# A change to a kernel

A Trainium2 kernel in Tile for eight cores. Each change is traced through the code before it is run; then its result is given, and at the end why.

## The inputs

From the reference program:

~~~python
kernel_name = 'mk_conv_attn_hybrid_d2_conv_nhwc768_r4_7c8586'
~~~

The reference program's inputs, by name, type and shape, before any split over the cores:

~~~text
x: bfloat16 [16, 16, 16, 192]
L0_conv_W1: bfloat16 [192, 192]
L0_conv_b1: bfloat16 [192]
L1_attn_ln_w: bfloat16 [192]
L1_attn_ln_b: bfloat16 [192]
L1_attn_W_hidden: bfloat16 [768, 192]
L1_attn_b_hidden: bfloat16 [768]
L1_attn_W_qk: bfloat16 [32, 192]
L1_attn_b_qk: bfloat16 [32]
L1_attn_gamma: bfloat16 [2, 32]
L1_attn_beta: bfloat16 [2, 32]
L1_attn_W_out: bfloat16 [192, 384]
L1_attn_b_out: bfloat16 [192]
L1_ffn_Wr: bfloat16 [8, 192]
L1_ffn_Wi: bfloat16 [8, 768, 192]
L1_ffn_bi: bfloat16 [8, 768]
L1_ffn_Wo: bfloat16 [8, 192, 768]
L1_ffn_bo: bfloat16 [8, 192]
~~~

## The kernel

This version passes the check below. Parts that the changes do not touch are left out, as marked.

~~~python
import ml_dtypes
import numpy as np
from concourse import mybir
F32 = mybir.dt.float32
BF = mybir.dt.bfloat16
U32 = mybir.dt.uint32
I32 = mybir.dt.int32
AF = mybir.ActivationFunctionType
OP = mybir.AluOpType
SHARD8 = ("core_a", "core_b", "hbm")
def input_shard_spec():
    return {
        "x": (SHARD8, None, None, None),
        "L1_ffn_Wi": (SHARD8, None, None),
        "L1_ffn_Wo": (SHARD8, None, None),
    }
def _dct_tables():
    k = np.arange(3)[:, None]
    i = np.arange(3)[None, :]
    c = np.cos(np.pi / 3 * (i + 0.5) * k) * np.where(k == 0, 1 / np.sqrt(3), np.sqrt(2 / 3))
    fwd = np.zeros((256, 324))
    inv = np.zeros((324, 256))
    for y in range(18):
        for x in range(18):
            tok = min(y, 15) * 16 + min(x, 15)
            for a in range(3):
                for b in range(3):
                    pos = (a * 3 + b) * 36 + (y // 3) * 6 + x // 3
                    w = c[a, y % 3] * c[b, x % 3]
                    fwd[tok, pos] += w
                    if y < 16 and x < 16:
                        inv[pos, tok] += w
    return fwd, inv
ORDER = """
A.gn_square B.gn_square A.gn_sum B.gn_sum A.gn_sum A.dct.0 A.gn_group B.gn_sum A.gn_group
B.dct.1 A.gn_rstd B.gn_group A.gn_rstd B.gn_group w_w1 w_w1 A.dct.1 A.gn_rstd
B.gn_rstd A.norm.0 B.dct.0 B.gn_rstd B.gn_rstd A.gn_shift A.norm.1 A.norm.1 w_hidden.0
A.norm.0 A.mix.0 A.mix.1 B.gn_shift B.norm.0 w_hidden.0 w_hidden.1 A.mix.0 B.norm.0
A.mix.1 A.idct.0 A.idct.1 B.norm.1 B.norm.1 A.stats.0 w_small A.stats.1 w_hidden.1
w_small A.stats.0 A.stats.1 B.mix.1 A.aggr w_small A.aggr B.mix.0 A.center
B.mix.1 w_wi_rest B.mix.0 w_wi_rest B.idct.0 A.aggr A.center A.diag B.idct.1
A.diag t_silu w_small A.aggr A.turn.0 B.stats.1 A.turn.1 A.turn.0 w_out
A.turn.1 w_out B.stats.0 w_wi_main A.qk w_small A.gates.1 B.stats.1 A.qk
B.aggr w_wi_main A.gates.1 A.values.0 B.stats.0 A.qk A.qk A.gates.0 w_wo.1
A.sim.0 B.aggr A.values.0 w_wo.0 A.residual_coef A.sim.1 B.aggr A.gates.0 gather
B.center B.center A.sim.1 A.values.1 A.sim.0 B.diag B.diag A.mixv.1 A.mixv.1
A.mixv.0 A.values.1 A.residual_coef w_wo.1 A.mixv.0 A.sim.0 B.turn.0 A.sim.1 B.turn.1
B.turn.0 A.mixv.0 w_wo.0 B.turn.1 A.attn_out.1 A.mixv.1 A.attn_out.1 B.aggr A.mixv.0
B.qk B.values.1 B.qk A.mixv.1 B.values.0 A.attn_out.1 gather B.qk B.qk
B.values.1 B.gates.1 B.gates.0 B.values.0 B.gates.1 A.attn_out.1 B.residual_coef A.residual_coef A.attn_out.1
B.gates.0 B.sim.1 B.sim.0 A.attn_out.0 B.residual_coef B.sim.0 A.attn_out.0 B.sim.0 w_router
B.sim.1 A.attn_out.0 A.attn_out.0 A.attn_out.1 B.mixv.0 A.turn2.0 A.turn2.1 B.mixv.0 A.turn2.0
A.attn_out.0 B.sim.1 A.turn2.1 B.residual_coef B.mixv.0 A.attn_out.0 B.mixv.1 B.attn_out.0 A.aggr2
A.aggr2 B.attn_out.0 t_gelu A.turn2.1 B.mixv.1 A.turn2.0 B.mixv.0 A.aggr2 A.center2
B.mixv.1 A.turn2.1 A.center2 B.attn_out.0 A.center2 B.attn_out.1 A.turn2.0 B.mixv.1 B.attn_out.0
A.diag2 w_router B.attn_out.1 B.attn_out.0 A.diag2 w_router A.turn2.0 A.turn2.0 A.turn2.1
B.attn_out.1 B.attn_out.1 B.attn_out.0 A.turn2.1 B.attn_out.1 w_bi w_bi A.h0 A.router
B.attn_out.1 A.h0 B.turn2.1 B.aggr2 A.router B.aggr2 B.turn2.0 A.h0 B.center2
B.turn2.1 B.turn2.1 A.router A.router B.turn2.1 A.router A.h0 B.aggr2 A.router
B.turn2.0 B.center2 B.diag2 B.diag2 B.turn2.0 B.turn2.0 A.router B.center2 B.turn2.0
A.router B.turn2.1 A.router A.h0 A.h0 B.turn2.1 A.h0 B.turn2.0 A.router
A.h0 B.router A.router B.router B.router B.router A.bo A.h0 gate
B.router B.h0 B.h0 A.o0 B.h0 A.bo A.bo B.h0 B.router
B.h0 B.router A.bo B.router B.router B.h0 B.h0 h1 A.o0
B.router B.router B.bo h1 h1 h1 A.bo B.bo A.o0
B.bo A.o0 B.o0 B.bo B.bo h1 B.o0 h1 h1
B.o0 B.o0
""".split()
ON_ACT = """
z0hi_0 z1hi_0 z1lo_0 lnf y0_0 y1_0 wut y0_1 nt1_0
wot1 yc1_1 nt1_1 rl1_0 wrt0 rl1_1 at1_1 rl0_1 f0_0
f1_0 dh1_0 ft0_0 ft1_0 f0_1 ft0_1 wht0 wht1
""".split()
def _pick(key, vec, act):
    (act if key in ON_ACT else vec)()
def _drive(nc, steps, order):
    for name in order:
        next(steps[name], None)
    for step in steps.values():
        for _ in step:
            pass
def kernel(tc, ins, outs):
    nc = tc.nc
    out = outs[0]
    bf = ml_dtypes.bfloat16
    fwd, inv = _dct_tables()
    fwd_t = fwd.reshape(128, 2, 324)
    inv_t = inv.reshape(3, 108, 128, 2).transpose(1, 0, 3, 2)
    inv_p = np.zeros((128, 3, 2, 128))
    inv_p[:108] = inv_t
    grp = np.zeros((128, 96), np.float32)
    grp[:96] = np.kron(np.eye(16), np.ones((6, 6)) / (6.0 * 256.0))
    ci_dram = nc.inline_tensor(np.eye(128).astype(bf), name="ci")
    ca = np.concatenate([fwd_t.reshape(128, 648).astype(bf), grp.view(bf)], axis=1)
    ca_dram = nc.inline_tensor(ca, name="ca")
    iota = np.tile(np.arange(8, dtype=np.float32)[None, :], (128, 1))
    cb = np.concatenate([inv_p.reshape(128, 768).astype(bf), iota.view(bf)], axis=1)
# ... lines 98 to 100 left out
    ) as hp:
        x_sb = cp.tile([128, 2, 2, 192], BF, name="x_sb")
        x_v = ins["x"][:, :, :, :].rearrange("i h w c -> i (h w c)").rearrange("i (p t c) -> p i t c", p=128, t=2)
        nc.sync.dma_start(out=x_sb[:], in_=x_v)
        ci = cp.tile([128, 128], BF, name="ci_sb")
        nc.scalar.dma_start(out=ci[:], in_=ci_dram[:, :])
        cat = cp.tile([128, 840], BF, name="ca_sb")
        nc.sync.dma_start(out=cat[:], in_=ca_dram[:, :])
        wi_n = cp.tile([128, 6, 192], BF, name="wi_n")
        nc.scalar.dma_start(out=wi_n[:], in_=ins["L1_ffn_Wi"][0].rearrange("(p b) h -> p b h", p=128))
        w1_n = cp.tile([96, 2, 192], BF, name="w1_n")
        nc.sync.dma_start(out=w1_n[:], in_=ins["L0_conv_W1"].rearrange("(p b) i -> p b i", p=96))
        wo_n = cp.tile([96, 2, 768], BF, name="wo_n")
        nc.scalar.dma_start(out=wo_n[:], in_=ins["L1_ffn_Wo"][0].rearrange("(b p) f -> p b f", p=96))
        wh_n = cp.tile([128, 6, 192], BF, name="wh_n")
        nc.sync.dma_start(out=wh_n[:], in_=ins["L1_attn_W_hidden"].rearrange("(p b) h -> p b h", p=128))
        cbt = cp.tile([128, 784], BF, name="cb_sb")
        nc.sync.dma_start(out=cbt[:], in_=cb_dram[:, :])
        w1t = cp.tile([97, 2, 192], BF, name="w1t")
        nc.gpsimd.dma_start(out=w1t[96:97, 1, :], in_=ins["L0_conv_b1"].rearrange("(a c) -> a c", a=1))
        wht = cp.tile([97, 2, 768], BF, name="wht")
        nc.gpsimd.dma_start(out=wht[96:97, 1, :], in_=ins["L1_attn_b_hidden"].rearrange("(a c) -> a c", a=1))
        wqt = cp.tile([97, 2, 128], BF, name="wqt")
        nc.vector.memset(wqt[:], 0.0)
        nc.gpsimd.dma_start(out=wqt[96:97, 1, 0:32], in_=ins["L1_attn_b_qk"].rearrange("(a c) -> a c", a=1))
        s1 = cp.tile([128, 192], BF, name="s1")
        nc.vector.memset(s1[:], 0.0)
        s2 = cp.tile([128, 768], BF, name="s2")
        nc.vector.memset(s2[:], 0.0)
        bout = cp.tile([128, 192], BF, name="bout")
        nc.vector.memset(bout[:], 0.0)
        bo_sb = cp.tile([128, 192], BF, name="bo_sb")
# ... lines 133 to 138 left out
        wu_n = cp.tile([96, 2, 384], BF, name="wu_n")
# ... lines 140 to 148 left out
        wut = cp.tile([128, 3, 192], BF, name="wut")
        wrt = [cp.tile([128, 8], BF, name="wrt0"), cp.tile([128, 8], BF, name="wrt1")]
        nc.gpsimd.memset(wrt[1][:], 0.0)
        wit_all = cp.tile([128, 8, 1152], BF, name="wit_all")
        wot_all = cp.tile([128, 8, 6, 192], BF, name="wot_all")
        wit = cp.tile([128, 1152], BF, name="wit")
        wot = cp.tile([128, 6, 192], BF, name="wot")
        lnf = cp.tile([96, 4], F32, name="lnf")
        gbf = cp.tile([128, 4], F32, name="gbf")
        nc.vector.memset(gbf[:], 0.0)
        bit = cp.tile([128, 6, 8], F32, name="bit")
        ft = [cp.tile([128, 512], BF, name="ft0"), cp.tile([128, 512], BF, name="ft1")]
        ones = cp.tile([128, 256], BF, name="ones")
        nc.vector.memset(ones[:], 1.0)
        negh = cp.tile([128, 4], F32, name="negh")
        nc.vector.memset(negh[:], -0.5)
        warm = cp.tile([1, 8], F32, name="warm")
        nc.scalar.activation(warm[:], ones[0:1, 0:8], AF.Gelu)
        ev = [0]
        def evac(dst, src):
            ev[0] += 1
            if ev[0] % 2:
                nc.vector.tensor_copy(dst, src)
            else:
                nc.scalar.copy(dst, src)
        z_all = [
            [cp.tile([96, 324], BF, name=f"z0_{im}"), cp.tile([97, 324], BF, name=f"z1_{im}")] for im in range(2)
        ]
        nt_all = [
            [cp.tile([96, 256], BF, name=f"nt0_{im}"), cp.tile([97, 256], BF, name=f"nt1_{im}")] for im in range(2)
        ]
        for im in range(2):
            nc.vector.memset(z_all[im][1][96:97, :], 1.0)
            nc.gpsimd.memset(nt_all[im][1][96:97, :], 1.0)
        t2_all = [cp.tile([128, 2, 192], F32, name=f"t2_{im}") for im in range(2)]
        gelu_insts, silu_insts = [], []
        fp_cm = tc.psum_pool(name="psf", bufs=3)
        wpp_cm = tc.psum_pool(name="psw", bufs=2)
        fp, wpp = fp_cm.__enter__(), wpp_cm.__enter__()
        def pw(shape, dt, name):
            return wpp.tile(shape, dt, name=name, tag="w")
        def pim(im, shape, dt, name):
            return fp.tile(shape, dt, name=name, tag=f"i{im}")
        def keep_warm(dst, n_):
            for _ in range(n_):
                nc.tensor.matmul(dst, ones[:, 0:128], ones[:, 0 : dst.shape[-1]], start=True, stop=True)
                yield
        x2 = cp.tile([128, 2, 2, 192], BF, name="x2")
        gr = cp.tile([96, 4], F32, name="gr")
        gn = cp.tile([96, 4], F32, name="gn")
        gsum = cp.tile([96, 2, 2, 2], F32, name="gsum")
        gm = cp.tile([96, 2, 2, 2], F32, name="gm")
        gv = cp.tile([96, 4], F32, name="gv")
        pgs, pg2s = [None] * 2, [None] * 2
        def gn_square(im):
            nc.vector.tensor_tensor(x2[:, im], x_sb[:, im], x_sb[:, im], OP.mult)
            yield
        def gn_sum(im):
            pgs[im] = pim(im, [96, 2, 2], F32, "pg")
            for s, src in enumerate((x_sb, x2)):
                for h in range(2):
                    for t in range(2):
                        nc.tensor.matmul(
                            pgs[im][:, s, h : h + 1],
                            src[:, im, t, h * 96 : (h + 1) * 96],
                            ones[:, 0:1],
                            start=(t == 0),
                            stop=(t == 1),
                        )
            yield
            nc.vector.tensor_copy(gsum[:, im], pgs[im][:])
        def gn_group(im):
            pg2 = pim(im, [96, 4], F32, "pg2")
            nc.tensor.matmul(
                pg2[:], grp_s[0:96, :], gsum[:, im].rearrange("p a b -> p (a b)"), start=True, stop=True
            )
            yield
            nc.vector.tensor_copy(gm[:, im].rearrange("p a b -> p (a b)"), pg2[:])
        def gn_rstd(im):
            sl = slice(im * 2, im * 2 + 2)
            nc.vector.tensor_tensor(gv[:, sl], gm[:, im, 0], gm[:, im, 0], OP.mult)
            yield
            nc.vector.scalar_tensor_tensor(gv[:, sl], gm[:, im, 1], 1e-5, gv[:, sl], OP.add, OP.subtract)
            yield
            nc.gpsimd.tensor_tensor(gr[:, sl], gv[:, sl], negh[0:96, 0:2], OP.pow)
        def gn_shift(im):
            sl = slice(im * 2, im * 2 + 2)
            nc.vector.scalar_tensor_tensor(gn[:, sl], gm[:, im, 0], -3.0, gr[:, sl], OP.mult, OP.mult)
            yield
        def copy(key, dst, src):
            _pick(key, lambda: nc.vector.tensor_copy(dst, src), lambda: nc.scalar.copy(dst, src))
        def w_wi_main():
            pt = pw([128, 768], BF, "pt")
            for b in range(6):
                nc.tensor.transpose(pt[:, b * 128 : (b + 1) * 128], wi_n[:, b, 0:128], ident)
            yield
            copy("wit0", wit[:, 0:768], pt[:])
            yield
        def w_wi_rest():
            pt = pw([128, 384], BF, "pt")
            for i in range(2):
                for k in range(3):
                    nc.tensor.transpose(
                        pt[i * 64 : (i + 1) * 64, k * 128 : (k + 1) * 128], wi_n[:, 2 * k + i, 128:192], ident
                    )
            yield
            copy("wit1", wit[:, 768:1152], pt[:])
            yield
        def w_wo(g):
            wo_v = wo_n[:].rearrange("q h (p b) -> q h b p", b=6)
            pt = pw([128, 3, 192], BF, "pt")
            for b in range(3):
                for h in range(2):
                    nc.tensor.transpose(
                        pt[:, b, h * 96 : (h + 1) * 96], wo_v[:, h, g * 3 + b, :], ident[:96, :96]
                    )
            yield
            copy(f"wot{g}", wot[:, g * 3 : g * 3 + 3, :], pt[:])
            yield
        def w_w1():
            pt = pw([96, 2, 2, 96], BF, "pt")
            for ih in range(2):
                for b in range(2):
                    nc.tensor.transpose(pt[:, ih, b, :], w1_n[:, b, ih * 96 : (ih + 1) * 96], ident[:96, :96])
            yield
            copy("w1t", w1t[0:96].rearrange("c i (p b) -> c i b p", b=2), pt[:])
            yield
        def gather():
            with tc.collective(
                replica_groups=[list(range(8))], shared_outs=[wit_all[:], wot_all[:]], sems=2
            ) as cc:
# ... lines 280 to 291 left out
                cc.wait_inc(s1, i1, acquire=[wot_all[:]])
        def w_small():
            pt = pw([96, 2, 128], F32, "pt")
            for h in range(2):
                nc.tensor.matmul(pt[:, h, :], s1[:, h * 96 : (h + 1) * 96], ident, start=True, stop=True)
            yield
            copy("lnf", lnf[:], pt[:, 0, 32:36])
# ... lines 299 to 304 left out
            nc.vector.tensor_scalar(gk, gk, 1.0 / 256.0, None, OP.mult)
        def w_hidden(h):
            pt = pw([96, 6, 128], BF, "pt")
            for b in range(6):
                nc.tensor.transpose(pt[:, b, :], wh_n[:, b, h * 96 : (h + 1) * 96], ident)
            yield
            copy(f"wht{h}", wht[0:96, h, :].rearrange("c (p b) -> c b p", b=6), pt[:])
            yield
        def w_out():
            pt = pw([128, 3, 192], BF, "pt")
            for b in range(3):
                for h in range(2):
                    nc.tensor.transpose(
                        pt[:, b, h * 96 : (h + 1) * 96], wu_n[:, h, b * 128 : (b + 1) * 128], ident[:96, :96]
                    )
            yield
            copy("wut", wut[:], pt[:])
            yield
        def w_bi():
            pt = pw([128, 6, 8], F32, "pt")
            bi_v = s2[:].rearrange("e (p b) -> e b p", b=6)
            for b in range(6):
                nc.tensor.matmul(pt[:, b, :], bi_v[:, b, :], ident[:, 0:8], start=True, stop=True)
            yield
            copy("bit", bit[:], pt[:])
            yield
        def w_router():
            pt = pw([128, 2, 8], F32, "pt")
            for h in range(2):
                nc.tensor.matmul(
                    pt[:, h, :], s2[:, h * 128 : (h + 1) * 128], ident[:, 32:40], start=True, stop=True
                )
            yield
            copy("wrt0", wrt[0][:], pt[:, 0, :])
            yield
            copy("wrt1", wrt[1][0:64, :], pt[0:64, 1, :])
            yield
        class Image:
# ... lines 343 to 359 left out
                self.gate, self.vt = sb([128, 3, 256], BF, "gate"), sb([128, 3, 256], BF, "vt")
# ... lines 361 to 364 left out
            def sb(self, shape, dt, name):
                return cp.tile(shape, dt, name=f"{name}_{self.im}")
            def ps(self, shape, dt, name):
                return pim(self.im, shape, dt, name)
            def dct(self, h):
                self.pz[h] = self.ps([96, 324], F32, "pz")
                for t in range(2):
                    nc.tensor.matmul(
                        self.pz[h][:],
                        x_sb[:, self.im, t, h * 96 : (h + 1) * 96],
                        fwd_s[:, t * 324 : (t + 1) * 324],
                        start=(t == 0),
                        stop=(t == 1),
                    )
                yield
            def norm(self, h):
                z, pz, c = self.z[h], self.pz[h], self.im * 2 + h
                r, b = gr[:, c : c + 1], gn[:, c : c + 1]
# ... lines 383 to 394 left out
                yield
            def mix(self, part):
                js = ((0, 1), (2,))[part]
                pu = self.ps([108, 2, 192], F32, "pu")
# ... lines 399 to 409 left out
                )
            def idct(self, t):
                py = self.py[t] = self.ps([128, 192], F32, "py")
                nc.tensor.matmul(py[:], ident, x_sb[:, self.im, t, :], start=True, stop=False)
                for j in range(3):
                    nc.tensor.matmul(
                        py[:],
                        cbt[0:108, (j * 2 + t) * 128 : (j * 2 + t + 1) * 128],
                        self.g[:, j, :],
                        start=False,
                        stop=(j == 2),
                    )
                yield
            def stats(self, t):
                nc.vector.bn_stats(self.st[:, t, :], self.py[t][:])
                yield
                copy(f"y{t}_{self.im}", self.y[:, t, :], self.py[t][:])
                yield
            def aggr(self):
                for t in range(2):
                    nc.vector.bn_aggr(self.mv[:, t, :], self.st[:, t, :])
                yield
                nc.vector.tensor_scalar(self.va[:], self.mv[:, :, 1], 1.0 + 1e-5, 1e-10, OP.mult, OP.add)
                nc.vector.tensor_scalar(self.nm[:], self.mv[:, :, 0], -1.0, None, OP.mult)
                yield
                nc.gpsimd.tensor_tensor(self.rr[:], self.va[:], negh[:, 0:2], OP.pow)
                yield
                nc.vector.tensor_scalar(self.vb[:], self.mv[:, :, 1], 1e-5, None, OP.add)
                yield
            def center(self):
                for t in range(2):
                    y, yc = self.y[:, t, :], self.yc[:, t, :]
                    nm = self.nm[:, t : t + 1]
                    _pick(
                        f"yc{t}_{self.im}",
                        lambda: nc.vector.tensor_scalar(yc, y, nm, None, OP.add),
                        lambda: nc.scalar.activation(yc, y, AF.Identity, bias=nm),
                    )
                    yield
            def diag(self, dg, r, key):
                for t in range(2):
                    d, c = dg[:, t, :], r[:, t : t + 1]
                    _pick(
                        f"{key}{t}_{self.im}",
                        lambda: nc.vector.tensor_scalar(d, ident, c, None, OP.mult),
                        lambda: nc.scalar.mul(d, ident, c),
                    )
                    yield
            def turn(self, h):
                pn = self.ps([96, 256], F32, "pn")
                nt = self.nt[h]
                for t in range(2):
                    nc.tensor.matmul(
                        pn[:, t * 128 : (t + 1) * 128],
                        self.yc[:, t, h * 96 : (h + 1) * 96],
                        self.dg[:, t, :],
                        start=True,
                        stop=True,
                    )
                yield
                w, b = lnf[:, h : h + 1], lnf[:, 2 + h : 3 + h]
                _pick(
                    f"nt{h}_{self.im}",
                    lambda: nc.vector.tensor_scalar(nt[0:96, :], pn[:], w, b, OP.mult, OP.add),
                    lambda: nc.scalar.activation(nt[0:96, :], pn[:], AF.Identity, bias=b, scale=w),
                )
                yield
            def residual_coef(self):
                nc.gpsimd.tensor_tensor(self.r[:], self.vb[:], negh[:, 0:2], OP.pow)
                yield
                nc.vector.tensor_scalar(self.s1[:], self.r[:], 1.0, None, OP.add)
                yield
                nc.vector.tensor_tensor(self.nb[:], self.nm[:], self.r[:], OP.mult)
                yield
            def qk(self):
                pq = self.ps([128, 256], F32, "pq")
                nt = self.nt
                nc.tensor.matmul(pq[:], wqt[0:96, 0, :], nt[0][:], start=True, stop=False)
                nc.tensor.matmul(pq[:], wqt[0:97, 1, :], nt[1][:], start=False, stop=True)
                yield
                nc.scalar.activation(self.zq[:], pq[:], AF.Silu)
                yield
                for i, dst in enumerate((self.qt, self.kt)):
                    w, b = gbf[:, i : i + 1], gbf[:, 2 + i : 3 + i]
                    _pick(
                        f"qk{i}_{self.im}",
                        lambda: nc.vector.tensor_scalar(dst[:], self.zq[:], w, b, OP.mult, OP.add),
                        lambda: nc.scalar.activation(dst[:], self.zq[:], AF.Identity, bias=b, scale=w),
                    )
                    yield
            def values(self, t):
                nt = self.nt
                pv = self.ps([128, 384], F32, "pv")
                nc.tensor.matmul(
                    pv[:], nt[0][0:96, t * 128 : (t + 1) * 128], wht[0:96, 0, 0:384], start=True, stop=False
                )
                nc.tensor.matmul(
                    pv[:], nt[1][0:97, t * 128 : (t + 1) * 128], wht[0:97, 1, 0:384], start=False, stop=True
                )
                yield
                nc.scalar.activation(self.v[:, t, :], pv[:], AF.Silu)
            def sim(self, j):
                psim = self.ps([128, 256], F32, "psim")
                nc.tensor.matmul(psim[:], self.kt[:, j * 128 : (j + 1) * 128], self.qt[:], start=True, stop=True)
                yield
                rl, at = self.rl[:, j, :], self.at[:, j, :]
                _pick(
                    f"rl{j}_{self.im}",
                    lambda: nc.vector.tensor_scalar(rl, psim[:], 0.0, None, OP.max),
                    lambda: nc.scalar.activation(rl, psim[:], AF.Relu),
                )
                yield
                _pick(
                    f"at{j}_{self.im}",
                    lambda: nc.vector.tensor_tensor(at, rl, rl, OP.mult),
                    lambda: nc.scalar.activation(at, rl, AF.Square),
                )
                yield
            def gates(self, part):
                ks = ((0, 1), (2,))[part]
                nt = self.nt
                pgt = self.ps([128, 2, 256], F32, "pgt")
                for i, k in enumerate(ks):
                    c0 = 384 + k * 128
                    nc.tensor.matmul(
                        pgt[:, i, :], wht[0:96, 0, c0 : c0 + 128], nt[0][:], start=True, stop=False
                    )
                    nc.tensor.matmul(
                        pgt[:, i, :], wht[0:97, 1, c0 : c0 + 128], nt[1][:], start=False, stop=True
                    )
                yield
                nc.scalar.activation(self.gate[:, ks[0] : ks[0] + len(ks), :], pgt[:, 0 : len(ks), :], AF.Silu)
            def mixv(self, part):
                ks = ((0, 1), (2,))[part]
                pvt = self.ps([128, 2, 256], F32, "pvt")
                yield from keep_warm(pvt[:, 0, :], 2)
                for i, k in enumerate(ks):
                    for j in range(2):
                        nc.tensor.matmul(
                            pvt[:, i, :],
                            self.v[:, j, k * 128 : (k + 1) * 128],
                            self.at[:, j, :],
                            start=(j == 0),
                            stop=(j == 1),
                        )
                yield
                sl = slice(ks[0], ks[0] + len(ks))
                nc.vector.tensor_tensor(self.vt[:, sl, :], pvt[:, 0 : len(ks), :], self.gate[:, sl, :], OP.mult)
            def attn_out(self, t):
                pao = self.ps([128, 192], F32, "pao")
                yield from keep_warm(pao[:], 3)
                nc.tensor.matmul(pao[:], ones[:, 0:128], bout[:], start=True, stop=False)
                for k in range(3):
                    nc.tensor.matmul(
                        pao[:], self.vt[:, k, t * 128 : (t + 1) * 128], wut[:, k, :], start=False, stop=(k == 2)
                    )
                yield
                nc.vector.scalar_tensor_tensor(
                    self.t2[:, t, :], self.y[:, t, :], self.s1[:, t : t + 1], pao[:], OP.mult, OP.add
                )
                yield
                nc.vector.bn_stats(self.st2[:, t, :], self.t2[:, t, :])
            def aggr2(self):
                for t in range(2):
                    nc.vector.bn_aggr(self.mv2[:, t, :], self.st2[:, t, :])
                yield
                nc.vector.tensor_scalar(self.va2[:], self.mv2[:, :, 1], 1e-5, None, OP.add)
                nc.vector.tensor_scalar(self.nm2[:], self.mv2[:, :, 0], -1.0, None, OP.mult)
                yield
                nc.gpsimd.tensor_tensor(self.r2[:], self.va2[:], negh[:, 0:2], OP.pow)
            def center2(self):
                for t in range(2):
                    f, t2 = self.f[:, t, 0:192], self.t2[:, t, :]
                    nm = self.nm2[:, t : t + 1]
                    _pick(
                        f"f{t}_{self.im}",
                        lambda: nc.vector.tensor_scalar(f, t2, nm, None, OP.add),
                        lambda: nc.scalar.activation(f, t2, AF.Identity, bias=nm),
                    )
                    yield
                nc.gpsimd.tensor_copy(self.f[:, :, 192:256], self.f[:, :, 128:192])
                yield
            def turn2(self, h):
                pf = self.ps([128, 256], F32, "pf")
                yield from keep_warm(pf[:], 4)
                c0 = self.im * 256
                for t in range(2):
                    nc.tensor.matmul(
                        pf[:, t * 128 : (t + 1) * 128],
                        self.f[:, t, h * 128 : (h + 1) * 128],
                        self.dg2[:, t, :],
                        start=True,
                        stop=True,
                    )
                yield
                copy(f"ft{h}_{self.im}", ft[h][:, c0 : c0 + 256], pf[:])
                yield
        acc = [cp.tile([128, 2, 192], F32, name=f"acc{im}") for im in range(2)]
        o_sb = [cp.tile([128, 2, 192], BF, name=f"o_sb{im}") for im in range(2)]
        wgt = [cp.tile([128, 2, 8], F32, name=f"wgt{im}") for im in range(2)]
        every = [cp.tile([128, 8, 2, 192], BF, name=f"every{im}") for im in range(2)]
        wgb_all = [cp.tile([128, 2, 128], BF, name=f"wgb_{im}") for im in range(2)]
        for im in range(2):
            nc.gpsimd.memset(wgb_all[im][:], 0.0)
        def router(im):
            t0 = im * 2
            def sb(shape, dt, name):
                return cp.tile(shape, dt, name=f"{name}_{im}")
            plg = pw([128, 2, 8], F32, "plg")
            for t in range(2):
                ts_ = slice((t0 + t) * 128, (t0 + t + 1) * 128)
                nc.tensor.matmul(plg[:, t, :], ft[0][:, ts_], wrt[0][:], start=True, stop=False)
                nc.tensor.matmul(plg[:, t, :], ft[1][:, ts_], wrt[1][:], start=False, stop=True)
            yield
            lg, mx, ix = sb([128, 2, 8], F32, "lg"), sb([128, 2, 8], F32, "mx"), sb([128, 2, 8], U32, "ix")
# ... lines 625 to 659 left out
        def bias_out(im):
            wgb = wgb_all[im]
            def sb(shape, dt, name):
                return cp.tile(shape, dt, name=f"{name}_{im}")
# ... lines 664 to 671 left out
            for t in range(2):
                nc.tensor.matmul(pbo[:, t, :], wt[:, t, :], bo_sb[:], start=True, stop=True)
            yield
            for t in range(2):
# ... lines 676 to 686 left out
        rest_rows = [slice((b % 2) * 64, (b % 2) * 64 + 64) for b in range(6)]
        def main_mm(e, b, dst, lo, n_):
            nc.tensor.matmul(
                dst, wit_all[:, e, b * 128 : (b + 1) * 128], ft[0][:, lo : lo + n_], start=True, stop=False
            )
        def rest_mm(e, b, dst, lo, n_):
            nc.tensor.matmul(
                dst,
                wit_all[rest_rows[b], e, rest_cols[b]],
                ft[1][rest_rows[b], lo : lo + n_],
                start=False,
                stop=True,
            )
        def hidden_ring(e, im):
            ht = hp.tile([128, 6, 256], BF, name="ht1", bufs=4)
            hidden_out[e, im] = (ht, 0)
            ph, ready = {}, 0
            for k in range(0, 6, 2):
                while ready < min(6, k + 3):
                    ph[ready] = pim(im, [128, 256], F32, ("ph", "qh")[im])[:]
                    main_mm(e, ready, ph[ready], im * 256, 256)
                    ready += 1
                for b in (k, k + 1):
                    rest_mm(e, b, ph[b], im * 256, 256)
                yield
                for b in (k, k + 1):
                    nc.scalar.activation(ht[:, b, :], ph[b], AF.Gelu, bias=bit[:, b, e : e + 1])
                    yield
        ring = [0]
        def hidden(e, ims=(0, 1), banks=6):
            lo, n_ = ims[0] * 256, len(ims) * 256
            ph = []
            for b in range(6):
                at = ring[0] % 7 if banks == 7 else b
                ring[0] += 1
                if at < 6:
                    ph.append(pim(at // 3, [128, n_], F32, ("ph", "qh")[at // 3])[:])
                else:
                    ph.append(pw([128, n_], F32, "po")[:])
            for b in range(6):
                main_mm(e, b, ph[b], lo, n_)
            for b in range(6):
                rest_mm(e, b, ph[b], lo, n_)
            ht = hp.tile([128, 6, n_], BF, name=f"ht{len(ims)}", bufs=6 - 2 * len(ims))
            for im in ims:
                hidden_out[e, im] = (ht, im * 256 - lo)
            yield
            for b in range(6):
                nc.scalar.activation(ht[:, b, :], ph[b], AF.Gelu, bias=bit[:, b, e : e + 1])
                yield
        def project_both(e, im):
            ht, col = hidden_out[e, im]
            po = pw([128, 2, 192], F32, "po")
            for t in range(2):
                c0 = col + t * 128
                for b in range(6):
                    nc.tensor.matmul(
                        po[:, t, :], ht[:, b, c0 : c0 + 128], wot_all[:, e, b, :], start=(b == 0), stop=(b == 5)
                    )
            for t in range(2):
                nc.vector.scalar_tensor_tensor(
                    (acc if e < 7 else o_sb)[im][:, t, :],
                    po[:, t, :],
                    wgt[im][:, t, e : e + 1],
                    acc[im][:, t, :],
                    OP.mult,
                    OP.add,
                )
        def project(e, im, ts_=(0, 1)):
            ht, col = hidden_out[e, im]
            for t in ts_:
                po = pw([128, 192], F32, "po")
                c0 = col + t * 128
                for b in range(6):
                    nc.tensor.matmul(
                        po[:], ht[:, b, c0 : c0 + 128], wot_all[:, e, b, :], start=(b == 0), stop=(b == 5)
                    )
                yield
                nc.vector.scalar_tensor_tensor(
                    (acc if e < 7 else o_sb)[im][:, t, :],
                    po[:],
                    wgt[im][:, t, e : e + 1],
                    acc[im][:, t, :],
                    OP.mult,
                    OP.add,
                )
                yield
        def exchange():
# ... lines 775 to 781 left out
            ) as cc:
                incs = []
                for sem, (dst, src) in zip(cc.sems, parts):
                    incs.append(
                        cc.remote_dma_broadcast_einops(dst, src, remote_sem=sem, repeat="R p f -> S p R f")
                    )
                    yield
                for sem, inc, (dst, _) in zip(cc.sems, incs, parts):
                    cc.wait_inc(sem, inc, acquire=[dst])
        def store(im):
            o_v = out[:, :, :, :].rearrange("(r i) h w c -> i r (h w c)", i=2)[im].rearrange(
                "r (p f) -> p r f", p=128
            )
            nc.sync.dma_start(out=o_v, in_=every[im][:].rearrange("p r t c -> p r (t c)"))
        def gate():
            for im in range(2):
                for t in range(2):
                    nc.vector.tensor_copy(every[im][0:1, 0, t, 0:1], ft[0][0:1, 0:1])
            yield
        def run(gen):
            for _ in gen:
                pass
        A, B = Image(0), Image(1)
        def table(func):
            nc.scalar.activation(warm[:], ones[0:1, 0:8], func)
            yield
        steps = {
            "A.gn_square": gn_square(0),
            "A.gn_sum": gn_sum(0),
            "B.gn_square": gn_square(1),
            "B.gn_sum": gn_sum(1),
            "A.gn_group": gn_group(0),
            "A.dct.0": A.dct(0),
            "B.gn_group": gn_group(1),
            "A.gn_rstd": gn_rstd(0),
            "B.gn_rstd": gn_rstd(1),
            "A.dct.1": A.dct(1),
            "w_wi_main": w_wi_main(),
            "w_wi_rest": w_wi_rest(),
            "w_w1": w_w1(),
            "A.gn_shift": gn_shift(0),
            "A.norm.0": A.norm(0),
            "A.norm.1": A.norm(1),
            "B.dct.0": B.dct(0),
            "B.dct.1": B.dct(1),
            "B.gn_shift": gn_shift(1),
            "A.mix.0": A.mix(0),
            "B.norm.0": B.norm(0),
            "B.norm.1": B.norm(1),
            "A.mix.1": A.mix(1),
            "w_wo.0": w_wo(0),
            "A.idct.0": A.idct(0),
            "B.mix.0": B.mix(0),
            "A.idct.1": A.idct(1),
            "B.mix.1": B.mix(1),
            "A.stats.0": A.stats(0),
            "w_wo.1": w_wo(1),
            "A.stats.1": A.stats(1),
            "gather": gather(),
            "B.idct.0": B.idct(0),
            "A.aggr": A.aggr(),
            "w_small": w_small(),
            "B.idct.1": B.idct(1),
            "A.center": A.center(),
            "w_hidden.0": w_hidden(0),
            "B.stats.0": B.stats(0),
            "A.diag": A.diag(A.dg, A.rr, "dg"),
            "B.stats.1": B.stats(1),
            "A.turn.0": A.turn(0),
            "A.turn.1": A.turn(1),
            "w_hidden.1": w_hidden(1),
            "B.aggr": B.aggr(),
            "A.residual_coef": A.residual_coef(),
            "A.qk": A.qk(),
            "B.center": B.center(),
            "B.diag": B.diag(B.dg, B.rr, "dg"),
            "A.values.0": A.values(0),
            "B.turn.0": B.turn(0),
            "B.turn.1": B.turn(1),
            "A.values.1": A.values(1),
            "B.residual_coef": B.residual_coef(),
            "A.sim.0": A.sim(0),
            "B.qk": B.qk(),
            "A.sim.1": A.sim(1),
            "A.gates.0": A.gates(0),
            "B.values.0": B.values(0),
            "A.gates.1": A.gates(1),
            "B.values.1": B.values(1),
            "B.sim.0": B.sim(0),
            "A.mixv.0": A.mixv(0),
            "B.sim.1": B.sim(1),
            "A.mixv.1": A.mixv(1),
            "w_out": w_out(),
            "B.gates.0": B.gates(0),
            "B.gates.1": B.gates(1),
            "A.attn_out.0": A.attn_out(0),
            "B.mixv.0": B.mixv(0),
            "A.attn_out.1": A.attn_out(1),
            "B.mixv.1": B.mixv(1),
            "A.aggr2": A.aggr2(),
            "A.center2": A.center2(),
            "B.attn_out.0": B.attn_out(0),
            "B.attn_out.1": B.attn_out(1),
            "w_bi": w_bi(),
            "w_router": w_router(),
            "A.diag2": A.diag(A.dg2, A.r2, "dh"),
            "B.aggr2": B.aggr2(),
            "A.turn2.0": A.turn2(0),
            "A.turn2.1": A.turn2(1),
            "B.center2": B.center2(),
            "B.diag2": B.diag(B.dg2, B.r2, "dh"),
            "B.turn2.0": B.turn2(0),
            "B.turn2.1": B.turn2(1),
            "t_silu": table(AF.Silu),
            "t_gelu": table(AF.Gelu),
            "A.router": router(0),
            "B.router": router(1),
            "gate": gate(),
            "A.h0": hidden_ring(0, 0),
            "B.h0": hidden(0, (1,)),
            "h1": hidden(1),
            "A.bo": bias_out(0),
            "B.bo": bias_out(1),
            "A.o0": project(0, 0),
            "B.o0": project(0, 1),
        }
        order_cm = tc.manual_schedule(
            engines={
                mybir.EngineType.PE,
                mybir.EngineType.Activation,
                mybir.EngineType.DVE,
                mybir.EngineType.Pool,
            }
        )
        order_cm.__enter__()
        _drive(nc, steps, ORDER)
        for e in range(2, 5):
            run(hidden(e))
            for im in range(2):
                run(project(e - 1, im))
        run(hidden(5, (0,), 7))
        for im in range(2):
            project_both(4, im)
        run(hidden(6, (0,), 7))
        project_both(5, 0)
        run(hidden(7, (0,), 7))
        project_both(6, 0)
        run(hidden(5, (1,), 7))
        project_both(7, 0)
        sends = exchange()
        next(sends)
        run(hidden(6, (1,), 7))
        project_both(5, 1)
        run(hidden(7, (1,), 7))
        project_both(6, 1)
        for t in range(2):
            run(project(7, 1, (t,)))
            next(sends)
        run(sends)
        store(0)
        store(1)
        order_cm.__exit__(None, None, None)
        wpp_cm.__exit__(None, None, None)
        fp_cm.__exit__(None, None, None)
~~~

## The check

Each version is built for the chip and then run in the instruction-level simulator with its race detector on. The run must end, and the outputs must be finite and agree with the reference within bounds. A version can fail by a data race, a semaphore race, a deadlock, NaN or inf, wrong values, a read of memory that it has not written, or a refusal by the build. The simulator fills memory that was never written with NaN and refuses most reads of bytes that still belong to an earlier tile. Tile gives a tile its slot at its first write; tiles of one tag take their slots in the order in which the code first writes them, while other ready work may be reordered; a deadlock over slots is found when the kernel is built.

## Change 1, to the kernel above

~~~diff
--- before.py
+++ after.py
@@ -32,47 +32,53 @@
                         inv[pos, tok] += w
     return fwd, inv
 ORDER = """
-A.gn_square B.gn_square A.gn_sum B.gn_sum A.gn_sum A.dct.0 A.gn_group B.gn_sum A.gn_group
-B.dct.1 A.gn_rstd B.gn_group A.gn_rstd B.gn_group w_w1 w_w1 A.dct.1 A.gn_rstd
-B.gn_rstd A.norm.0 B.dct.0 B.gn_rstd B.gn_rstd A.gn_shift A.norm.1 A.norm.1 w_hidden.0
-A.norm.0 A.mix.0 A.mix.1 B.gn_shift B.norm.0 w_hidden.0 w_hidden.1 A.mix.0 B.norm.0
-A.mix.1 A.idct.0 A.idct.1 B.norm.1 B.norm.1 A.stats.0 w_small A.stats.1 w_hidden.1
-w_small A.stats.0 A.stats.1 B.mix.1 A.aggr w_small A.aggr B.mix.0 A.center
-B.mix.1 w_wi_rest B.mix.0 w_wi_rest B.idct.0 A.aggr A.center A.diag B.idct.1
-A.diag t_silu w_small A.aggr A.turn.0 B.stats.1 A.turn.1 A.turn.0 w_out
-A.turn.1 w_out B.stats.0 w_wi_main A.qk w_small A.gates.1 B.stats.1 A.qk
-B.aggr w_wi_main A.gates.1 A.values.0 B.stats.0 A.qk A.qk A.gates.0 w_wo.1
-A.sim.0 B.aggr A.values.0 w_wo.0 A.residual_coef A.sim.1 B.aggr A.gates.0 gather
-B.center B.center A.sim.1 A.values.1 A.sim.0 B.diag B.diag A.mixv.1 A.mixv.1
-A.mixv.0 A.values.1 A.residual_coef w_wo.1 A.mixv.0 A.sim.0 B.turn.0 A.sim.1 B.turn.1
-B.turn.0 A.mixv.0 w_wo.0 B.turn.1 A.attn_out.1 A.mixv.1 A.attn_out.1 B.aggr A.mixv.0
-B.qk B.values.1 B.qk A.mixv.1 B.values.0 A.attn_out.1 gather B.qk B.qk
-B.values.1 B.gates.1 B.gates.0 B.values.0 B.gates.1 A.attn_out.1 B.residual_coef A.residual_coef A.attn_out.1
-B.gates.0 B.sim.1 B.sim.0 A.attn_out.0 B.residual_coef B.sim.0 A.attn_out.0 B.sim.0 w_router
-B.sim.1 A.attn_out.0 A.attn_out.0 A.attn_out.1 B.mixv.0 A.turn2.0 A.turn2.1 B.mixv.0 A.turn2.0
-A.attn_out.0 B.sim.1 A.turn2.1 B.residual_coef B.mixv.0 A.attn_out.0 B.mixv.1 B.attn_out.0 A.aggr2
-A.aggr2 B.attn_out.0 t_gelu A.turn2.1 B.mixv.1 A.turn2.0 B.mixv.0 A.aggr2 A.center2
-B.mixv.1 A.turn2.1 A.center2 B.attn_out.0 A.center2 B.attn_out.1 A.turn2.0 B.mixv.1 B.attn_out.0
-A.diag2 w_router B.attn_out.1 B.attn_out.0 A.diag2 w_router A.turn2.0 A.turn2.0 A.turn2.1
-B.attn_out.1 B.attn_out.1 B.attn_out.0 A.turn2.1 B.attn_out.1 w_bi w_bi A.h0 A.router
-B.attn_out.1 A.h0 B.turn2.1 B.aggr2 A.router B.aggr2 B.turn2.0 A.h0 B.center2
-B.turn2.1 B.turn2.1 A.router A.router B.turn2.1 A.router A.h0 B.aggr2 A.router
-B.turn2.0 B.center2 B.diag2 B.diag2 B.turn2.0 B.turn2.0 A.router B.center2 B.turn2.0
-A.router B.turn2.1 A.router A.h0 A.h0 B.turn2.1 A.h0 B.turn2.0 A.router
-A.h0 B.router A.router B.router B.router B.router A.bo A.h0 gate
-B.router B.h0 B.h0 A.o0 B.h0 A.bo A.bo B.h0 B.router
-B.h0 B.router A.bo B.router B.router B.h0 B.h0 h1 A.o0
-B.router B.router B.bo h1 h1 h1 A.bo B.bo A.o0
-B.bo A.o0 B.o0 B.bo B.bo h1 B.o0 h1 h1
-B.o0 B.o0
+A.gn_square B.gn_square A.gn_sum A.gn_sum B.gn_sum A.gn_group B.gn_sum A.dct.0 B.gn_group
+A.gn_group A.gn_rstd A.gn_rstd B.mixv.0 B.gn_group A.dct.1 A.attn_out.0 B.gn_rstd A.gn_rstd
+A.mixv.1 A.norm.0 w_w1 B.attn_out.1 B.gn_rstd A.gn_shift A.norm.1 B.dct.1 w_w1
+B.dct.0 B.gn_rstd A.norm.0 B.gn_shift A.norm.1 B.norm.0 B.norm.0 A.mix.0 A.mix.1
+A.mix.0 A.mix.1 w_small B.norm.1 A.idct.0 B.norm.1 w_small A.idct.1 B.mix.1
+B.mix.0 w_small A.attn_out.1 A.stats.0 B.attn_out.1 A.stats.1 w_hidden.0 w_small A.stats.0
+A.aggr B.mix.1 A.attn_out.0 A.aggr w_hidden.1 A.attn_out.0 A.stats.1 A.aggr B.attn_out.0
+A.center B.mix.0 B.idct.0 A.center B.stats.0 w_hidden.0 B.idct.1 B.stats.1 w_out
+A.diag w_hidden.1 A.diag A.turn.1 A.turn.0 B.aggr A.mixv.0 B.stats.0 B.stats.1
+w_out B.aggr w_wi_rest A.turn.0 A.turn.1 w_wi_main B.aggr A.turn2.1 w_small
+A.values.0 B.turn2.1 B.center B.turn2.1 B.mixv.0 A.qk A.aggr B.diag w_wi_main
+w_wi_rest gather A.qk A.gates.0 w_wo.0 B.diag B.center B.turn.1 A.residual_coef
+A.qk B.turn.0 A.turn2.0 w_wo.1 A.qk A.turn2.1 B.turn.0 B.mixv.1 A.values.0
+B.attn_out.0 A.attn_out.1 A.turn2.1 A.gates.0 A.sim.0 A.sim.0 B.turn.1 t_silu A.sim.1
+A.values.1 B.qk B.values.0 A.sim.1 B.turn2.0 A.sim.0 A.values.1 A.mixv.0 B.qk
+A.sim.1 B.values.0 B.aggr A.mixv.0 A.gates.1 B.attn_out.1 A.mixv.1 A.residual_coef w_wo.0
+A.mixv.1 B.qk A.mixv.0 A.gates.1 w_wo.1 B.qk B.values.1 B.mixv.1 B.sim.0
+A.turn2.0 A.mixv.1 A.attn_out.1 B.residual_coef B.sim.0 B.sim.1 A.attn_out.0 A.attn_out.1 B.values.1
+A.residual_coef B.sim.0 B.sim.1 B.gates.0 A.attn_out.0 B.sim.1 B.gates.1 B.gates.0 B.attn_out.0
+A.attn_out.1 gather B.mixv.0 A.turn2.0 w_router w_bi A.attn_out.0 A.attn_out.1 B.mixv.1
+A.aggr2 B.gates.1 A.aggr2 B.mixv.0 B.mixv.1 A.center2 A.aggr2 A.turn2.0 A.turn2.1
+A.diag2 B.attn_out.0 A.center2 B.turn2.1 B.residual_coef w_router A.diag2 A.center2 B.residual_coef
+w_bi B.attn_out.0 A.turn2.0 A.turn2.1 w_router A.turn2.0 A.turn2.1 B.attn_out.1 B.attn_out.1
+A.router B.attn_out.0 A.h0 A.h0 B.turn2.0 B.attn_out.1 A.h0 B.aggr2 A.router
+A.h0 B.aggr2 B.turn2.1 B.center2 A.router B.center2 B.aggr2 B.turn2.0 A.router
+A.router B.diag2 B.diag2 B.turn2.0 B.center2 A.router B.turn2.0 A.router A.router
+A.h0 B.turn2.0 A.router A.h0 A.router B.turn2.1 A.router B.turn2.1 A.h0
+B.router A.bo B.router A.h0 gate A.bo B.router A.h0 B.router
+B.h0 A.bo A.bo B.router B.router B.h0 B.h0 B.router B.h0
+B.router B.router B.router A.o0 B.h0 B.router B.h0 B.h0 h1
+t_gelu A.bo A.o0 B.bo h1 h1 A.o0 h1 h1
+B.bo B.bo A.o0 B.o0 B.bo B.bo B.o0 h1 B.o0
+h1 B.o0
 """.split()
 ON_ACT = """
-z0hi_0 z1hi_0 z1lo_0 lnf y0_0 y1_0 wut y0_1 nt1_0
-wot1 yc1_1 nt1_1 rl1_0 wrt0 rl1_1 at1_1 rl0_1 f0_0
-f1_0 dh1_0 ft0_0 ft1_0 f0_1 ft0_1 wht0 wht1
+z0hi_0 z1hi_0 z1hi_1 z1lo_1 y0_0 gbf nt1_0 y1_1 y0_1
+rl1_0 wot1 nt1_1 qk0_1 rl1_1 at1_1 f0_0 f1_0 wrt0
+dh1_0 wrt1 ft0_0 bit f1_1 ft1_1 wht0 wht1
 """.split()
 def _pick(key, vec, act):
     (act if key in ON_ACT else vec)()
+FILL = """
+t0_0_2 t1_0_3 t0_0_3 t0_1_1 t0_1_2 t0_1_3
+""".split()
+def _fill(key, mm):
+    if key in FILL:
+        mm()
 def _drive(nc, steps, order):
     for name in order:
         next(steps[name], None)
@@ -189,9 +195,14 @@
             return wpp.tile(shape, dt, name=name, tag="w")
         def pim(im, shape, dt, name):
             return fp.tile(shape, dt, name=name, tag=f"i{im}")
-        def keep_warm(dst, n_):
-            for _ in range(n_):
-                nc.tensor.matmul(dst, ones[:, 0:128], ones[:, 0 : dst.shape[-1]], start=True, stop=True)
+        def keep_warm(key, dst, n_):
+            for i in range(n_):
+                _fill(
+                    f"{key}_{i}",
+                    lambda: nc.tensor.matmul(
+                        dst, ones[:, 0:128], ones[:, 0 : dst.shape[-1]], start=True, stop=True
+                    ),
+                )
                 yield
         x2 = cp.tile([128, 2, 2, 192], BF, name="x2")
         gr = cp.tile([96, 4], F32, name="gr")
@@ -542,7 +553,7 @@
             def mixv(self, part):
                 ks = ((0, 1), (2,))[part]
                 pvt = self.ps([128, 2, 256], F32, "pvt")
-                yield from keep_warm(pvt[:, 0, :], 2)
+                yield from keep_warm(f"v{part}_{self.im}", pvt[:, 0, :], 2)
                 for i, k in enumerate(ks):
                     for j in range(2):
                         nc.tensor.matmul(
@@ -557,7 +568,7 @@
                 nc.vector.tensor_tensor(self.vt[:, sl, :], pvt[:, 0 : len(ks), :], self.gate[:, sl, :], OP.mult)
             def attn_out(self, t):
                 pao = self.ps([128, 192], F32, "pao")
-                yield from keep_warm(pao[:], 3)
+                yield from keep_warm(f"a{t}_{self.im}", pao[:], 3)
                 nc.tensor.matmul(pao[:], ones[:, 0:128], bout[:], start=True, stop=False)
                 for k in range(3):
                     nc.tensor.matmul(
@@ -591,7 +602,7 @@
                 yield
             def turn2(self, h):
                 pf = self.ps([128, 256], F32, "pf")
-                yield from keep_warm(pf[:], 4)
+                yield from keep_warm(f"t{h}_{self.im}", pf[:], 4)
                 c0 = self.im * 256
                 for t in range(2):
                     nc.tensor.matmul(
@@ -713,7 +724,7 @@
                     nc.scalar.activation(ht[:, b, :], ph[b], AF.Gelu, bias=bit[:, b, e : e + 1])
                     yield
         ring = [0]
-        def hidden(e, ims=(0, 1), banks=6):
+        def hidden(e, ims=(0, 1), banks=6, groups=(6,)):
             lo, n_ = ims[0] * 256, len(ims) * 256
             ph = []
             for b in range(6):
@@ -723,10 +734,13 @@
                     ph.append(pim(at // 3, [128, n_], F32, ("ph", "qh")[at // 3])[:])
                 else:
                     ph.append(pw([128, n_], F32, "po")[:])
-            for b in range(6):
-                main_mm(e, b, ph[b], lo, n_)
-            for b in range(6):
-                rest_mm(e, b, ph[b], lo, n_)
+            k = 0
+            for group in groups:
+                for b in range(k, k + group):
+                    main_mm(e, b, ph[b], lo, n_)
+                for b in range(k, k + group):
+                    rest_mm(e, b, ph[b], lo, n_)
+                k += group
             ht = hp.tile([128, 6, n_], BF, name=f"ht{len(ims)}", bufs=6 - 2 * len(ims))
             for im in ims:
                 hidden_out[e, im] = (ht, im * 256 - lo)
@@ -919,9 +933,9 @@
             run(hidden(e))
             for im in range(2):
                 run(project(e - 1, im))
-        run(hidden(5, (0,), 7))
+        run(hidden(5, (0,)))
         for im in range(2):
-            project_both(4, im)
+            run(project(4, im))
         run(hidden(6, (0,), 7))
         project_both(5, 0)
         run(hidden(7, (0,), 7))
~~~

### Trace

1. The diff in its order.
 - `ORDER` is rewritten. It moves steps of the PE, Activation, DVE and Pool queues and first writes of tags `i0`, `i1` (3 banks each) and `w` (2).
 - `ON_ACT` gains z1hi_1, z1lo_1, gbf, y1_1, qk0_1, wrt1, bit, f1_1, ft1_1. It loses z1lo_0, lnf, y1_0, wut, yc1_1, rl0_1, f0_1, ft1_0, ft0_1.
 - `FILL`/`_fill` are new, and `keep_warm` takes a key: a filler matmul may be skipped, but its `yield` stays.
 - `mixv`, `attn_out`, `turn2` pass keys v…, a…, t….
 - `hidden` gains `groups=(6,)`.
 - The tail uses `hidden(5, (0,))` and `run(project(4, im))`.

2. Which fillers survive? `FILL` holds only t keys: A.turn2.0 emits at its 3rd and 4th `next`, A.turn2.1 at its 4th, B.turn2.0 at its 2nd, 3rd and 4th. `mixv` emits none, so its `pvt` is first written at the 3rd `next`. `attn_out` first writes `pao` at the 4th. Early tokens such as B.mixv.0 in row 2 only call `pim`, and a slot goes to the first write. The lambda in `keep_warm` runs at once, so `dst` is not stale. A skipped filler leaves nothing unwritten: the real matmuls start with `start=True` over every column later read.

3. Start of each image. A.gn_sum runs twice before A.gn_group reads `gsum`; B likewise. A.gn_rstd's third `next` (writes `gr`) precedes A.norm.0 and A.gn_shift; B.gn_rstd's third precedes B.gn_shift and B.norm.0. A.norm.0's first `next` precedes A.gn_shift, whose result is `gn`. Could it read `gn` unwritten? Part of `norm` is left out; in the old order its first `next` also came before A.gn_shift, and `norm` is not edited, so that first segment meets the same state. Its second `next` comes after in both.

4. `i0`, first part: pg and pg2 are evacuated, pz0 and pz1 live, both norms finish, then pu for mix.0 and mix.1. The second pu takes a third or freed bank, and its release is already queued. A.idct.0 follows both mix second halves; w_w1's copy comes before mix. `i1` repeats this: B.norm.1's second `next` comes before B.mix.1, and B.idct.0 after B.mix.0's second.

5. `w` tag early: w_w1 closes; w_small opens; w_hidden.0 opens after w_small's third `next`; w_small's fourth runs; then w_hidden.1 opens while w_hidden.0's copy is still ahead. Does that need three banks? It could only if `w_small` reads `pt` at its fifth `next`. Lines 299 to 304 are left out. Printed: lnf is copied at the second `next`, and the last statement scales `gk` without naming `pt`; old and new lists both give five tokens. The printed fifth segment contains no shown `pt` read, so nothing printed holds a third bank.

6. Attention of image A. A.aggr: bn_aggr after both bn_stats, nm before A.center, rr before A.diag. A.turn reads yc and dg after two tokens each, and lnf was written. wht is complete before A.values.0, and w_small's fifth token comes before A.qk. `i0`: pv0 and pq, then pgt after qk's Silu frees pq; both pv0 and pgt are read before psim0 and psim1. pv1 comes after sim.0's read. Then pvt0 (3rd token of A.mixv.0), pgt1 and pvt1 make exactly three, and all are consumed before pao0. Inputs of A.mixv.0: v by both values, at by both third sim tokens, all earlier.

7. A.attn_out.0 writes `pao` at its fourth token, after A.mixv.1's fourth finished `vt`; wut came from w_out. Its stt reads `self.s1`, written at A.residual_coef's second token. The vb it needs is A.aggr's fourth token, one row earlier. This dependency chain closes.

8. Image B: B.mixv.0's third token follows B.values.1's second and B.sim.1's third. `i1` then holds pgt1, pvt0, pvt1, three banks; the release of pgt1 is B.gates.1, queued before B.attn_out.0's fourth token. B.residual_coef's second precedes B.attn_out.0's stt.

9. The dangerous fillers are those that seize a bank early. A.turn2.0's 3rd token comes after both A.attn_out stts, so one bank is taken; A.turn2.1's 4th takes a second. Both are copied to ft before A.h0, which opens three `i0` banks at once. B.turn2.0's 2nd token takes an `i1` bank after B.attn_out.1's stt; B.turn2.1 opens at its fifth. Both are copied before B.h0 opens three of each tag. A.turn2 real matmuls (5th tokens) follow A.center2's third and A.diag2's second; B's follow B.center2's third and B.diag2's second.

10. `gather` sends wit after w_wi_main and w_wi_rest are both copied; its second token follows both w_wo copies, and A.h0 is later. Its body is partly left out. A.router follows wrt0, wrt1 and both A ft copies; w_bi's copy precedes the first Gelu.

11. A.h0 has 9 productive tokens: 3 main tiles, two Gelus, then ph3 and ph4 into freed banks, then ph5 after Gelu b2. The ninth falls before B.h0. B.h0 has seven tokens, all before h1, which fills six banks. Router gets 11 tokens and bo 5, as before. A.o0's first `po` comes after A.bo's fourth. B.bo's first comes after A.o0's second, and B.o0's first after A.o0's fourth. `router` and `bias_out` are partly left out, so their exact reads of `w` cannot be counted; the printed tokens leave at most one `po` beside them.

12. Tail: `groups=(6,)` gives k=0, mains 0..5 then rests 0..5, the same sequence as before. `hidden(5, (0,))` uses at=b, three of each tag, after expert 4's six Gelus. `ring` still advances: 30 to 36, so `hidden(6, …, 7)` starts at 36 % 7 = 1 as before. `project(4, im)` writes po [128,192] in `w`, one per t, each followed by its stt: two slots suffice. `acc` is used since e = 4 < 7. ht1 has 4 buffers, and A.h0's and B.h0's are released by their projects.

13. Operands moved to Activation: qk0_1 is an Identity with per-partition scale and bias, which the Trainium skill's ScalarE page lists as ordinary operands; y1_1, wrt1, bit and ft1_1 are PSUM reads into SBUF, which the PSUM page allows that engine. f1_1 takes nm2, written at B.aggr2's second token.

14. Weighing. Every traced read and every traced slot release points backward in the code order, so the four ordered queues cannot close a cycle. The riskiest new access is w_hidden.1's third `w` request in step 5, closed as far as printed by w_small's fourth token coming first. Next is A.turn2.0's early filler, closed by the two A.attn_out stts. The forecast is a pass, with the left-out bodies as the remaining doubt.

Verdict before the run: it passes the check (chance of passing: 87 in 100).

### Result

The version passed the check.

## Why change 1 passed

A near version deadlocked:

~~~text
concourse.bass_interp.DeadlockException: Deadlock detected!
Tile pz_300 (needed by I-301, InstMatmult from kernel.py::386) is waiting for a slot of tag 'i0' of pool 'psf' (bufs=3); all of that tag's slots are held by pao_297, pf_261, pz_288.
If the tiles on a line above must be live at the same time, raise bufs= for their tag or give some of them another tag.
Core 0, ins I-302, InstMatmult from kernel.py::386 deadlocked waiting for instruction I-301, InstMatmult from kernel.py::386 to start in instruction I-302
Core 0, ins I-304, InstMatmult from kernel.py::286 deadlocked waiting for instruction I-302, InstMatmult from kernel.py::386 to start in instruction I-304
[cut]
~~~

From that version to this one:

~~~diff
--- before.py
+++ after.py
@@ -33,50 +33,47 @@
     return fwd, inv
 ORDER = """
-A.turn2.1 B.turn2.0 A.gn_square B.gn_square A.gn_sum B.gn_sum A.gn_sum A.gn_group A.dct.0
-A.gn_group B.gn_sum A.gn_rstd A.gn_rstd B.gn_group A.attn_out.0 A.gn_rstd A.dct.1 w_w1
-B.gn_group A.norm.0 B.gn_rstd B.gn_rstd A.gn_shift A.norm.1 B.dct.1 B.gn_rstd A.norm.0
-B.dct.0 w_w1 A.norm.1 A.mix.1 A.attn_out.0 A.mix.0 B.gn_shift A.attn_out.0 w_small
-A.mix.0 B.norm.0 A.mix.1 w_wo.1 A.idct.0 B.norm.1 B.mixv.1 A.mixv.1 B.norm.1
-B.norm.0 w_small A.idct.1 w_small A.stats.0 w_small B.mix.0 A.turn2.1 B.mix.1
-A.mixv.0 w_wo.1 A.stats.1 A.aggr A.aggr A.stats.0 w_out B.mix.0 w_out
-A.center w_hidden.1 B.mix.1 B.idct.0 A.attn_out.1 A.stats.1 A.aggr B.stats.0 w_hidden.1
-A.diag B.idct.1 B.stats.1 A.mixv.0 A.diag B.aggr B.stats.0 w_hidden.0 B.aggr
-A.center A.turn.0 A.turn.1 A.attn_out.1 w_wi_rest A.turn.1 B.stats.1 A.turn2.0 w_hidden.0
-A.turn2.1 A.attn_out.1 B.attn_out.0 A.mixv.1 w_wi_rest A.turn.0 w_wi_main w_wi_main A.qk
-A.gates.0 B.turn2.1 B.aggr B.diag B.center A.qk w_small B.mixv.1 B.attn_out.1
-w_router B.center A.values.0 B.diag A.gates.0 A.qk B.turn.1 A.qk A.values.0
-B.attn_out.0 B.turn.0 w_wo.0 A.sim.0 B.turn.0 A.turn2.0 B.turn.1 A.sim.0 A.sim.1
-A.sim.1 A.turn2.1 A.values.1 gather A.sim.0 A.values.1 B.qk B.qk B.values.1
-A.sim.1 B.mixv.0 B.qk A.mixv.0 w_router t_silu A.aggr B.values.1 B.attn_out.0
-B.qk A.mixv.0 A.gates.1 B.aggr A.gates.1 A.mixv.1 A.mixv.1 B.sim.0 w_wo.0
-A.turn2.0 B.sim.1 B.sim.0 A.residual_coef B.values.0 A.attn_out.0 B.attn_out.1 B.sim.1 A.residual_coef
-A.attn_out.1 B.gates.0 B.mixv.0 B.turn2.1 A.attn_out.0 B.gates.1 gather A.attn_out.1 B.sim.0
-B.residual_coef w_router A.attn_out.0 B.values.0 A.attn_out.1 B.sim.1 B.mixv.0 A.aggr2 B.gates.0
-B.attn_out.1 B.residual_coef B.gates.1 A.aggr2 B.mixv.0 B.mixv.1 B.turn2.0 A.aggr2 B.mixv.1
-A.center2 A.diag2 A.turn2.0 A.diag2 A.center2 A.center2 B.attn_out.0 B.attn_out.0 B.attn_out.1
-A.turn2.0 B.attn_out.1 B.attn_out.0 A.turn2.1 t_gelu B.attn_out.1 B.aggr2 A.turn2.0 A.turn2.1
-w_bi w_bi B.aggr2 A.h0 A.h0 A.residual_coef A.router B.center2 A.router
-B.turn2.0 B.aggr2 B.center2 B.turn2.1 B.turn2.1 A.h0 B.diag2 A.router B.turn2.0
-A.h0 A.router A.router B.center2 B.diag2 A.router B.turn2.0 A.router B.turn2.0
-B.turn2.1 A.h0 A.router B.turn2.1 A.router A.h0 A.router A.h0 A.router
-A.h0 B.router B.router B.residual_coef B.router B.router A.h0 B.router A.bo
-B.router B.router A.bo B.h0 B.router A.o0 B.h0 B.h0 B.h0
-B.router B.router gate A.bo B.h0 A.bo B.h0 B.h0 h1
-A.o0 B.router B.bo h1 A.bo h1 h1 A.o0 B.bo
-B.bo A.o0 B.o0 h1 h1 B.bo B.bo B.o0 B.o0
+A.gn_square B.gn_square A.gn_sum A.gn_sum B.gn_sum A.gn_group B.gn_sum A.dct.0 B.gn_group
+A.gn_group A.gn_rstd A.gn_rstd B.mixv.0 B.gn_group A.dct.1 A.attn_out.0 B.gn_rstd A.gn_rstd
+A.mixv.1 A.norm.0 w_w1 B.attn_out.1 B.gn_rstd A.gn_shift A.norm.1 B.dct.1 w_w1
+B.dct.0 B.gn_rstd A.norm.0 B.gn_shift A.norm.1 B.norm.0 B.norm.0 A.mix.0 A.mix.1
+A.mix.0 A.mix.1 w_small B.norm.1 A.idct.0 B.norm.1 w_small A.idct.1 B.mix.1
+B.mix.0 w_small A.attn_out.1 A.stats.0 B.attn_out.1 A.stats.1 w_hidden.0 w_small A.stats.0
+A.aggr B.mix.1 A.attn_out.0 A.aggr w_hidden.1 A.attn_out.0 A.stats.1 A.aggr B.attn_out.0
+A.center B.mix.0 B.idct.0 A.center B.stats.0 w_hidden.0 B.idct.1 B.stats.1 w_out
+A.diag w_hidden.1 A.diag A.turn.1 A.turn.0 B.aggr A.mixv.0 B.stats.0 B.stats.1
+w_out B.aggr w_wi_rest A.turn.0 A.turn.1 w_wi_main B.aggr A.turn2.1 w_small
+A.values.0 B.turn2.1 B.center B.turn2.1 B.mixv.0 A.qk A.aggr B.diag w_wi_main
+w_wi_rest gather A.qk A.gates.0 w_wo.0 B.diag B.center B.turn.1 A.residual_coef
+A.qk B.turn.0 A.turn2.0 w_wo.1 A.qk A.turn2.1 B.turn.0 B.mixv.1 A.values.0
+B.attn_out.0 A.attn_out.1 A.turn2.1 A.gates.0 A.sim.0 A.sim.0 B.turn.1 t_silu A.sim.1
+A.values.1 B.qk B.values.0 A.sim.1 B.turn2.0 A.sim.0 A.values.1 A.mixv.0 B.qk
+A.sim.1 B.values.0 B.aggr A.mixv.0 A.gates.1 B.attn_out.1 A.mixv.1 A.residual_coef w_wo.0
+A.mixv.1 B.qk A.mixv.0 A.gates.1 w_wo.1 B.qk B.values.1 B.mixv.1 B.sim.0
+A.turn2.0 A.mixv.1 A.attn_out.1 B.residual_coef B.sim.0 B.sim.1 A.attn_out.0 A.attn_out.1 B.values.1
+A.residual_coef B.sim.0 B.sim.1 B.gates.0 A.attn_out.0 B.sim.1 B.gates.1 B.gates.0 B.attn_out.0
+A.attn_out.1 gather B.mixv.0 A.turn2.0 w_router w_bi A.attn_out.0 A.attn_out.1 B.mixv.1
+A.aggr2 B.gates.1 A.aggr2 B.mixv.0 B.mixv.1 A.center2 A.aggr2 A.turn2.0 A.turn2.1
+A.diag2 B.attn_out.0 A.center2 B.turn2.1 B.residual_coef w_router A.diag2 A.center2 B.residual_coef
+w_bi B.attn_out.0 A.turn2.0 A.turn2.1 w_router A.turn2.0 A.turn2.1 B.attn_out.1 B.attn_out.1
+A.router B.attn_out.0 A.h0 A.h0 B.turn2.0 B.attn_out.1 A.h0 B.aggr2 A.router
+A.h0 B.aggr2 B.turn2.1 B.center2 A.router B.center2 B.aggr2 B.turn2.0 A.router
+A.router B.diag2 B.diag2 B.turn2.0 B.center2 A.router B.turn2.0 A.router A.router
+A.h0 B.turn2.0 A.router A.h0 A.router B.turn2.1 A.router B.turn2.1 A.h0
+B.router A.bo B.router A.h0 gate A.bo B.router A.h0 B.router
+B.h0 A.bo A.bo B.router B.router B.h0 B.h0 B.router B.h0
+B.router B.router B.router A.o0 B.h0 B.router B.h0 B.h0 h1
+t_gelu A.bo A.o0 B.bo h1 h1 A.o0 h1 h1
+B.bo B.bo A.o0 B.o0 B.bo B.bo B.o0 h1 B.o0
 h1 B.o0
 """.split()
 ON_ACT = """
-z0hi_0 z1hi_0 z1lo_0 z0lo_0 lnf y0_0 y1_0 gbf nt0_0
-rl1_0 wot1 nt0_1 rl0_1 at0_1 rl1_1 at1_1 f1_0 wrt0
-wrt1 ft0_0 ft1_0 dh0_1 ft1_1 wt_0 wht0 wht1
+z0hi_0 z1hi_0 z1hi_1 z1lo_1 y0_0 gbf nt1_0 y1_1 y0_1
+rl1_0 wot1 nt1_1 qk0_1 rl1_1 at1_1 f0_0 f1_0 wrt0
+dh1_0 wrt1 ft0_0 bit f1_1 ft1_1 wht0 wht1
 """.split()
 def _pick(key, vec, act):
     (act if key in ON_ACT else vec)()
 FILL = """
-v0_0_0 v0_0_1 v0_1_0 v0_1_1 v1_0_0 v1_0_1 v1_1_0 v1_1_1 a0_0_0
-a0_0_1 a0_0_2 a0_1_0 a0_1_1 a0_1_2 a1_0_0 a1_0_1 a1_0_2 a1_1_0
-a1_1_1 a1_1_2 t0_0_0 t0_0_1 t0_0_2 t0_0_3 t0_1_0 t0_1_1 t0_1_2
-t0_1_3 t1_0_0 t1_0_1 t1_0_2 t1_0_3 t1_1_0 t1_1_1 t1_1_2 t1_1_3
+t0_0_2 t1_0_3 t0_0_3 t0_1_1 t0_1_2 t0_1_3
 """.split()
 def _fill(key, mm):
~~~

Tag `i0` has three slots, and the place most likely to break was a filler taking one before image A's DCT finished. In this version `A.turn2.1` first runs after both A norms, and `A.attn_out.0`'s first token comes after `A.dct.1`. Neither writes there, because `_fill` emits only listed keys and `t1_0_0` and `a0_0_0` are not listed; the yields stay. `pao` is first written at the fourth token, `pf` of `A.turn2.1` at its fourth (`t1_0_3`).

The near version listed those keys. `A.turn2.1` headed its order, so `t1_0_0` wrote a `pf`; `A.dct.0` took a `pz`; `A.attn_out.0` then wrote `pao` just before `A.dct.1`, which needed a fourth slot. The message says so: `pz_300` waits while `pao_297, pf_261, pz_288` hold all three. The first two are released only by reads after later PE work, queued behind the blocked matmul. `pz_288` is released by `A.norm.0`, whose second token follows `A.norm.1`'s first, which needs `A.dct.1`; that link is likely, since `norm` is left out.

The rule, Tile's slot at first write, comes from the stated check. The message agrees, since it ties the slot of `pz_300` to the matmul that needs it, but in the near version each of the named tiles is written in the token that creates it, so that run alone cannot tell the first write from the `tile()` call.

On a chip. No chip run of this version is shown, and a pass in the simulator leaves that open.

The trace in hindsight. Step 2 decided it: it found which fillers survive and that early tokens take no slot; step 9 placed the surviving ones after the reads that free the banks. The token counts recheck: `A.h0` 9, `B.h0` 7, router 11, bo 5, and `ring` from 30 to 36, giving 36 % 7 = 1. Steps 3, 4, 5, 10 and 11 rested partly on left-out bodies. The pass settles, for the build and simulator, that `w_hidden.1` gets a `w` slot in time, whichever holder frees it, and that the `w` requests of `router`, `bias_out` and `A.o0` close no cycle.

To carry over. When warm-up matmuls become selectable and the step order is rewritten, find each pool tile's first emitted write, then count the tag's live tiles there, against what must run on the same queue before each is released.
